# A change to a kernel

A Trainium2 kernel in Tile. Each change is traced through the code before it is run; then its result is given, and at the end why.

## The kernel

This version passes the check below. Parts that the changes do not touch are left out, as marked.

~~~python
from contextlib import ExitStack
import concourse.bass as bass
import concourse.tile as tile
from concourse import mybir
from concourse.masks import make_identity
from concourse._compat import with_exitstack
F32 = mybir.dt.float32
I32 = mybir.dt.int32
AF = mybir.ActivationFunctionType
ALU = mybir.AluOpType
AX = mybir.AxisListType
PSUM = bass.MemoryType.PSUM
P = 128
NEG = -1.0e30
EPS = 1e-5
@with_exitstack
def kernel_body(ctx: ExitStack, tc: tile.TileContext, a: dict, out: bass.AP):
    nc = tc.nc
    NB, S, D = a["x"].shape
    assert S == P
    T = NB * S
    KD = D // P
    H, HD = 16, 16
    HH = H // KD
    HQ = HH // 2
    VW = 2 * HD
    GB = 4
    NG = NB // GB
    GT = GB * S
    E0, F0 = a["L0_ffn_W2"].shape[0], a["L0_ffn_W2"].shape[1]
    E1, F1 = a["L1_ffn_W1"].shape[0], a["L1_ffn_W1"].shape[2]
# ... lines 32 to 38 stand in the diff
    LE = 2 * F0 * KD
    const = ctx.enter_context(tc.tile_pool(name="const", bufs=1))
    res = ctx.enter_context(tc.tile_pool(name="res", bufs=1))
    x0p = ExitStack()
    wp = ctx.enter_context(tc.tile_pool(name="wp", bufs=1))
    small = ctx.enter_context(tc.tile_pool(name="small", bufs=3))
# ... lines 45 to 53 left out
    x_sb = res.tile([P, NB, D], F32, name="x_sb")
    rsp, kvs = ExitStack(), ExitStack()
    rowp = rsp.enter_context(tc.tile_pool(name="rowp", bufs=2, side="right"))
    kvp = kvs.enter_context(tc.tile_pool(name="kvp", bufs=2, side="right"))
    xnp = x0p.enter_context(tc.tile_pool(name="xnp", bufs=1))
    w0p = x0p.enter_context(tc.tile_pool(name="w0p", bufs=1))
    at0 = ExitStack()
    ap0 = at0.enter_context(tc.tile_pool(name="at0", bufs=2))
    xnT = xnp.tile([P, KD, T], F32, name="xnT")
    def load_x(g):
        nc.sync.dma_start(
            x_sb[:, g * GB : (g + 1) * GB, :],
            a["x"][g * GB : (g + 1) * GB].rearrange("b p d -> p b d"),
        )
    def load_cols(name, shape, engine, pool=None):
        t = (pool or const).tile(shape, a[name].dtype, name=f"c_{name}", bufs=1)
        engine.dma_start(t, a[name])
        return t
    def load_row(name, n, engine, pool=None):
        t = (pool or const).tile([P, n], F32, name=f"r_{name}", bufs=1)
        engine.dma_start(t, a[name].rearrange("(o n) -> o n", o=1).broadcast_to([P, n]))
        return t
    def load_w(name, n, engine, pool=None):
# ... lines 77 to 123 stand in the diff
        half = heads[j * HQ * HD : (j + 1) * HQ * HD, :]
        nc.gpsimd.affine_select(
            out=half, in_=half, compare_op=ALU.is_ge, fill=0.0,
            base=0, pattern=[[-HD, HQ]], channel_multiplier=1,
        )
        nc.gpsimd.affine_select(
# ... lines 130 to 135 stand in the diff
        allow_small_or_imprecise_dtypes=True,
    )
    tri = const.tile([P, P], F32, name="tri")
    nc.gpsimd.memset(tri, 1.0)
    nc.gpsimd.affine_select(
        out=tri, in_=tri, compare_op=ALU.is_gt, fill=0.0,
        base=0, pattern=[[1, P]], channel_multiplier=-1,
    )
    ones = const.tile([P, P], F32, name="ones")
    nc.gpsimd.memset(ones, 1.0)
    tokid = const.tile([P, NB], I32, name="tokid")
    nc.gpsimd.iota(tokid, pattern=[[S, NB]], base=0, channel_multiplier=1)
    pidx0 = xnp.tile([P, NP0], F32, name="pidx0")
    nc.gpsimd.iota(
        pidx0, pattern=[[P, NP0]], base=0, channel_multiplier=0,
        allow_small_or_imprecise_dtypes=True,
    )
    low0 = xnp.tile([P, E0, E0], F32, name="low0")
    nc.gpsimd.memset(low0, 1.0)
    nc.gpsimd.affine_select(
        out=low0, in_=low0, compare_op=ALU.is_ge, fill=0.0,
        base=0, pattern=[[1, E0], [-1, E0]], channel_multiplier=0,
    )
    eidx = const.tile([P, E1], F32, name="eidx")
    nc.gpsimd.iota(
        eidx, pattern=[[1, E1]], base=0, channel_multiplier=0,
        allow_small_or_imprecise_dtypes=True,
    )
    ebase = const.tile([P, E1], F32, name="ebase")
    nc.gpsimd.iota(
        ebase, pattern=[[T, E1]], base=0, channel_multiplier=0,
        allow_small_or_imprecise_dtypes=True,
    )
    iidx = const.tile([P, NT1], F32, name="iidx")
    nc.gpsimd.iota(
        iidx, pattern=[[1, NT1]], base=0, channel_multiplier=0,
        allow_small_or_imprecise_dtypes=True,
    )
    low = const.tile([P, E1, E1], F32, name="low")
    nc.gpsimd.memset(low, 1.0)
    nc.gpsimd.affine_select(
# ... lines 177 to 202 stand in the diff
                xn = small.tile([P, D], F32, tag="xn", name=f"xn_{name}_{j}")
# ... lines 204 to 210 stand in the diff
                c = k * 2 + j
                nc.tensor.transpose(
                    pt[:, c * P : (c + 1) * P], xn[:, k * P : (k + 1) * P], ident
                )
        nc.scalar.copy(dst[:, :, off : off + 2 * P], pt.rearrange("p (k t) -> p k t", k=KD))
    def attention(layer, E, w, dispatch):
        rw = router_w[layer]
        groups = {}
        ap = None
        def load_kv(g):
            n = f"{layer}_{g}"
            cT = kvp.tile([P, KD, GT], F32, tag="cT", name=f"cT_{n}", bufs=1)
            nc.sync.dma_start(
                cT,
                a["ctxT"][:, g * GT : (g + 1) * GT].rearrange("(k p) t -> p k t", p=P),
            )
            if layer == 0:
                early(g)
            kT = kvp.tile([P, KD, GT], F32, tag="kT", name=f"kT_{n}")
            groups[g] = {"cT": cT, "kT": kT, "v": vz[g % 2]}
        def keys(g, m):
            cT, kT = groups[g]["cT"], groups[g]["kT"]
            ps = psum_o(f"psk_{layer}_{g}_{m}")
            for k in range(KD):
                nc.tensor.matmul(
                    ps, w["Wk"][:, k, m * P : (m + 1) * P], cT[:, k, :],
                    start=(k == 0), stop=(k == KD - 1),
                )
            nc.scalar.activation(kT[:, m, :], ps, AF.Identity, bias=w["bk"][:, m : m + 1])
        def vals(g, i):
            cT, v = groups[g]["cT"], groups[g]["v"]
            ps = psum_o(f"psv_{layer}_{g}_{i}")
            for j in range(2):
                for k in range(KD):
                    nc.tensor.matmul(
                        ps[:, j * D : (j + 1) * D],
                        cT[:, k, (i + j) * P : (i + j + 1) * P], w["Wv"][:, k, :],
                        start=(k == 0), stop=(k == KD - 1),
                    )
            nc.scalar.copy(
                v[:, i : i + 2].rearrange("p i (r x) (z d) -> p (i r) (x z) d", x=2, z=2)[
                    :, :, 0::3, :
                ],
# ... lines 254 to 259 stand in the diff
                    ps[:, :D], w["bv"][:, k : k + 1].broadcast_to([P, P]), w["Wo"][:, k, :],
                    start=(k == 0), stop=(k == KD - 1),
                )
            t = kvp.tile([P, D], F32, name=f"cy_{layer}", bufs=1)
            nc.vector.tensor_tensor(t, ps[:, :D], w["bo"], ALU.add)
            nc.vector.tensor_scalar(t, t, tgx[:, layer : layer + 1], None, ALU.mult)
            w["c"] = t
        def q_stats(g, i):
            if i == 0:
                groups[g]["nT"] = kvp.tile(
                    [P, KD, GT], F32, tag="nT", name=f"nT_{layer}_{g}", bufs=1
                )
            mv = small.tile([P, 2, 2], F32, tag="mvq", name=f"mvq_{layer}_{g}_{i}")
            groups[g]["mv", i] = mv
            for j in range(2):
                norm_stats(g * GB + i + j, mv, j)
        def q_turn(g, i):
            norm_turn(
                g * GB + i, groups[g]["mv", i], groups[g]["nT"], i * P, f"q{layer}_{g}_{i}"
            )
        def q_product(g, m):
            n = f"{layer}_{g}"
            if m == 0:
                groups[g]["qT"] = kvp.tile([P, KD, GT], F32, tag="qT", name=f"qT_{n}")
                if layer == 1:
                    mrow = kvp.tile([P, GT], F32, tag="mrow", name=f"mrow_{g}", bufs=1)
                    nc.sync.dma_start(
                        mrow,
                        mask_d[g * GB : (g + 1) * GB, :]
                        .rearrange("(o b) s -> o (b s)", o=1).broadcast_to([P, GT]),
                    )
                    groups[g]["mrow"] = mrow
            nT, qT = groups[g]["nT"], groups[g]["qT"]
            ps = psum_o(f"psq_{n}_{m}")
            for k in range(KD):
                nc.tensor.matmul(
                    ps, w["Wq"][:, k, m * P : (m + 1) * P], nT[:, k, :],
                    start=(k == 0), stop=(k == KD - 1),
                )
            bias = w["bq"][:, m : m + 1]
            if layer == 0:
                nc.vector.tensor_scalar(qT[:, m, :], ps, bias, QK_SCALE, ALU.add, ALU.mult)
            else:
# ... lines 303 to 325 stand in the diff
            b, m = units[u]
            cols = slice((b % GB) * P, (b % GB + 1) * P)
            kd = ap.tile([P, HQ, P], F32, tag="kd", name=f"kd_{layer}_{u}", bufs=3)
            nc.gpsimd.tensor_tensor(
                kd,
                groups[b // GB]["kT"][:, m, cols].unsqueeze(1).broadcast_to([P, HQ, P]),
                heads.unsqueeze(2).broadcast_to([P, HQ, P]),
                ALU.mult,
            )
            kds[u] = kd
        def scores(u):
            b, m = units[u]
            cols = slice((b % GB) * P, (b % GB + 1) * P)
            qT, kd = groups[b // GB]["qT"], kds.pop(u)
            ps = psum_a(f"pss_{layer}_{u}")
            if layer == 0:
                for j in range(2):
                    nc.tensor.matmul(
                        ps[:, j, :], ident_b, causal_b.unsqueeze(1).broadcast_to([P, HQ, P]),
# ... lines 345 to 353 left out
            mx = small.tile([P, HH], F32, tag="mx", name=f"mx_{layer}_{u}")
# ... lines 355 to 448 left out
        def route_product(b):
# ... lines 450 to 462 left out
            else:
                nc.vector.tensor_tensor(
                    lg, src, router_b.unsqueeze(1).broadcast_to([P, 2, E]), ALU.add
                )
        def route_send(g):
            rows, lg = routes.pop(g)
            return dispatch(g, lg, rows)
        def route(g, pool):
# ... lines 471 to 475 left out
        def run(pool, along, leave=False):
            nonlocal ap
            ap = pool
            NU = len(units)
            first, then, last = {}, {}, {}
            senders = {}
            def piece(g):
                if g not in senders:
                    senders[g] = route_send(g)
# ... lines 485 to 503 stand in the diff
                put(then, u + 3, turn_inverse, b)
                put(last, u + 3, scale, b)
                put(then, u + 4, output, b)
                g = b // GB
# ... lines 508 to 525 stand in the diff
                for fn, args in then.pop(u, []):
                    fn(*args)
                if u < NU:
                    exps(u)
                if 0 <= u - 3 < NU:
                    values(u - 3)
# ... lines 532 to 538 stand in the diff
            return small.tile(shp, F32, tag=f"{tag}{len(shp)}", name=f"{tag}_{name}", bufs=2)
        rk = rank[:, E0 - E :].unsqueeze(1).broadcast_to(shape)
        cur, found = sc, []
        for i in range(2):
# ... lines 543 to 545 left out
            nc.vector.tensor_tensor(hot, cur, m.unsqueeze(2).broadcast_to(shape), ALU.is_equal)
            nc.vector.tensor_tensor(hot, hot, rk, ALU.mult)
            first = tmp("first", [P, nb])
            nc.vector.tensor_reduce(first, hot, AX.X, ALU.max)
            nc.vector.tensor_tensor(hot, hot, first.unsqueeze(2).broadcast_to(shape), ALU.is_equal)
            found.append((hot, m))
            if i == 0:
                cur = tmp("rest")
                nc.vector.scalar_tensor_tensor(cur, hot, NEG, sc, ALU.mult, ALU.add)
        return found
    zero = xnp.tile([P, RW], F32, name="zero")
    nc.gpsimd.memset(zero, 0.0)
    nc.gpsimd.iota(
        zero[:, D : D + 1].bitcast(I32), pattern=[[0, 1]], base=T, channel_multiplier=1
    )
    xs = tc.dram_tile([E1 * T + P, RW], F32, name="xs")
# ... lines 562 to 569 stand in the diff
                zero[:, :D].unsqueeze(1).broadcast_to([P, NP0, D]),
            )
        elif g == 1:
            for e in range(0, E0, 4):
# ... lines 574 to 586 left out
        n = E1 * T // P // 8
        xz = xs.rearrange("(n p) w -> p n w", p=P)
        if g >= 2:
            for i in range((g - 2) * 4, (g - 1) * 4):
                m = n + (i == 7)
                nc.sync.dma_start(
                    xz[:, i * n : i * n + m, :], zero.unsqueeze(1).broadcast_to([P, m, RW])
                )
    st0 = {}
    for name in ("cnt0", "room0", "off0"):
        st0[name] = xnp.tile([P, E0], F32, name=name)
        nc.vector.memset(st0[name], 0.0)
    base0 = xnp.tile([P, 1], F32, name="base0")
    nc.vector.memset(base0, 0.0)
    seen0 = xnp.tile([P, NP0], F32, name="seen0")
# ... lines 602 to 604 left out
    def send0(g, sc, rows):
        shape = [P, GB, E0]
        row = lambda t: t.unsqueeze(1).broadcast_to(shape)
        def tmp(tag, shp, dt=F32):
            return xnp.tile(shp, dt, tag="z" + tag, name=f"z{tag}_{g}")
# ... lines 610 to 619 left out
        cnt, room, off = st0["cnt0"], st0["room0"], st0["off0"]
        for i in range(GB):
            nc.vector.tensor_tensor(at[:, i, :], ps[:, i * E0 : (i + 1) * E0], cnt, ALU.add)
            nc.vector.tensor_tensor(cnt, cnt, ps[:, n + i * E0 : n + (i + 1) * E0], ALU.add)
        yield
        ri = tmp("ri", [P, E0], I32)
        nc.vector.tensor_scalar(ri, cnt, float(P - 1), None, ALU.add)
        nc.vector.tensor_scalar(ri, ri, -P, None, ALU.bitwise_and)
        need = tmp("need", [P, E0])
        nc.vector.tensor_copy(need, ri)
        more = tmp("more", [P, E0])
        nc.vector.tensor_tensor(more, need, room, ALU.subtract)
        lo = tmp("lo", [P, E0, E0])
        nc.vector.tensor_tensor(lo, low0, more.unsqueeze(1).broadcast_to([P, E0, E0]), ALU.mult)
        end = tmp("end", [P, E0])
        nc.vector.tensor_reduce(end, lo, AX.X, ALU.add)
        nc.vector.tensor_scalar(end, end, base0, None, ALU.add)
        jump = tmp("jump", [P, E0])
        nc.vector.tensor_tensor(jump, end, need, ALU.subtract)
        nc.vector.tensor_tensor(jump, jump, off, ALU.subtract)
        past = tmp("past", shape)
        nc.vector.tensor_tensor(past, at, row(room), ALU.is_ge)
        nc.vector.tensor_tensor(past, past, row(jump), ALU.mult)
        nc.vector.tensor_tensor(at, at, row(off), ALU.add)
        nc.vector.tensor_tensor(at, at, past, ALU.add)
        to = tmp("to", [P, 2, GB])
        for c, h in enumerate((h1, h2)):
            nc.vector.tensor_tensor(past, at, h, ALU.mult)
# ... lines 648 to 655 stand in the diff
                    out_offset=bass.IndirectOffsetOnAxis(ap=to0[:, g, c, i : i + 1], axis=0),
                    in_=rows[i // 2][:, i % 2, :D], in_offset=None,
                )
                tc.declare_no_dep(ins.ins, group="sent0", reason="rows are distinct")
                tc.add_to_no_dep_group("sent0", ins.ins)
        yield
        nc.vector.tensor_copy(base0, end[:, E0 - 1 : E0])
        nc.vector.tensor_tensor(more, need, room, ALU.is_gt)
        nc.vector.tensor_tensor(more, more, jump, ALU.mult)
        nc.vector.tensor_tensor(off, off, more, ALU.add)
        nc.vector.tensor_copy(room, need)
        big = tmp("big", [P, NP0, E0])
        shape_b = [P, NP0, E0]
        nc.vector.tensor_tensor(
            big, pidx0.unsqueeze(2).broadcast_to(shape_b),
            end.unsqueeze(1).broadcast_to(shape_b), ALU.is_ge,
        )
        part = tmp("part", [P, NP0])
        nc.vector.tensor_reduce(part, big, AX.X, ALU.add)
        nc.vector.tensor_tensor(seen0, seen0, part, ALU.add)
        yield
        ex = tmp("ex", shape)
        nc.vector.tensor_tensor(ex, sc, s1.unsqueeze(2).broadcast_to(shape), ALU.subtract)
        nc.scalar.activation(ex, ex, AF.Exp)
        sm = tmp("sm", [P, GB])
        nc.vector.tensor_reduce(sm, ex, AX.X, ALU.add)
        nc.vector.reciprocal(sm, sm)
        nc.vector.tensor_scalar(gate0[:, g, 0, :], sm, tgf[:, 0:1], None, ALU.mult)
# ... lines 684 to 693 stand in the diff
    nc.vector.tensor_copy(ecol0, seen0)
    nc.vector.tensor_scalar(ecol0, ecol0, E0 - 1, 8, ALU.bitwise_and, ALU.logical_shift_left)
    assert E0 == 16 and D == 256
    BECAUSE = "made on the chip from counts, and held to the table's ends there"
    got0 = {}
    def gather0(t):
# ... lines 700 to 706 stand in the diff
            )
            got0[t, c] = y
    def add0(t):
        g, i = t // GB, t % GB
        for c in range(2):
            nc.vector.scalar_tensor_tensor(
                x_sb[:, t, :], got0.pop((t, c)), gate0[:, g, c, i : i + 1], x_sb[:, t, :],
                ALU.mult, ALU.add,
            )
    with tc.tile_pool(name="f0", bufs=2, reuse_waits="tile") as fp:
        def shared_up(tb):
            hT = fp.tile([P, 2, GT], F32, tag="xT0", name=f"hs_{tb}")
            for c in range(2):
                ps = psum_a(f"pu0_{tb}_{c}")
                for j in range(2):
                    col = (j * 2 + c) * P
                    for k in range(KD):
                        nc.tensor.matmul(
                            ps[:, j, :], ws1[:, k, col : col + P],
                            xnT[:, k, tb * GT : (tb + 1) * GT],
                            start=(k == 0), stop=(k == KD - 1),
                        )
                sg = fp.tile([P, GT], F32, tag="sg", name=f"sgs_{tb}_{c}", bufs=3)
                nc.scalar.activation(sg, ps[:, 1, :], AF.Silu)
                nc.vector.tensor_tensor(hT[:, c, :], ps[:, 0, :], sg, ALU.mult)
# ... lines 732 to 747 left out
        def fetch0(u):
            xg = fp.tile([P, UN, D], F32, tag="xg0", name=f"xg0_{u}", bufs=3)
# ... lines 750 to 788 left out
        def turn_h0(u, h):
            pt = psum_t(f"ht0_{u}")
            for j in range(UN):
                nc.tensor.transpose(pt[:, j * P : (j + 1) * P], h[:, j, :], ident)
            hT = fp.tile([P, UN, P], F32, tag="hT0", name=f"hT0_{u}")
            nc.scalar.copy(hT.rearrange("p j t -> p (j t)"), pt)
            return hT
        def down0(u, hT):
            y = fp.tile([P, UN, D], F32, tag="y0", name=f"y0_{u}")
            for i in range(0, UN, 2):
# ... lines 799 to 810 left out
            nc.sync.dma_start(
                yb0[u * UN * P : (u + 1) * UN * P, :].rearrange("(j p) d -> p j d", p=P), y
            )
        wait = None
        for tb in range(NG):
            s = shared_up(tb)
            if wait is not None:
                shared_down(*wait)
            wait = s
        shared_down(*wait)
# ... lines 821 to 829 stand in the diff
            if u + 2 < NU:
                got.append(fetch0(u + 2))
            h = up0(u, xT) if u < NU else None
            if u + 1 < NU:
                xT = turn_x0(u + 1, got.pop(0))
# ... lines 835 to 857 stand in the diff
    w1_sb = w1p.tile([P, E1 * WE], F32, name="w1_sb")
    xacc = tc.dram_tile([T + P, D], F32, name="xacc")
    tabp = ctx.enter_context(tc.tile_pool(name="tabp", bufs=1))
# ... lines 861 to 863 left out
    cnt = res.tile([P, NB + 1, E1], F32, name="cnt")
    nc.vector.memset(cnt[:, 0, :], 0.0)
    def send(g, sc, rows):
        shape = [P, GB, E1]
        row = lambda t: t.unsqueeze(1).broadcast_to(shape)
        def tmp(tag, shp, dt=F32):
            return small.tile(shp, dt, tag=tag, name=f"{tag}_{g}", bufs=2)
# ... lines 871 to 873 left out
        yield
# ... lines 875 to 879 left out
        for i in range(GB):
            b = g * GB + i
            nc.vector.tensor_tensor(
                cnt[:, b + 1, :], cnt[:, b, :], ps[:, n + i * E1 : n + (i + 1) * E1], ALU.add
            )
        at = tmp("at", shape)
        nc.vector.tensor_tensor(
            at, ps[:, :n].rearrange("p (b e) -> p b e", e=E1),
            cnt[:, g * GB : (g + 1) * GB, :], ALU.add,
        )
        yield
# ... lines 891 to 896 left out
        nc.vector.tensor_scalar(g1, g1, tgf[:, 1:2], None, ALU.mult)
        for j, r in enumerate(rows):
            half = slice(2 * j, 2 * j + 2)
            nc.vector.tensor_tensor(r[:, :, D + 2], ex[:, half], g1[:, half], ALU.mult)
# ... lines 901 to 906 left out
        to = tmp("to", [P, 2, GB])
        for c, h in enumerate((h1, h2)):
            nc.vector.tensor_tensor(pick, at, h, ALU.mult)
            nc.vector.tensor_reduce(to[:, c, :], pick, AX.X, ALU.add)
        toi = tmp("toi", [P, 2, GB], I32)
        nc.vector.tensor_copy(toi, to)
        nc.vector.tensor_tensor(pick, h1, row(eidx), ALU.mult)
        for j, r in enumerate(rows):
# ... lines 915 to 926 stand in the diff
                    in_=rows[i // 2][:, i % 2, :], in_offset=None,
# ... lines 928 to 933 stand in the diff
        nc.vector.tensor_tensor(lo, low, n.unsqueeze(1).broadcast_to([P, E1, E1]), ALU.mult)
        end = tabp.tile([P, E1], F32, name=f"end_{name}")
        nc.vector.tensor_reduce(end, lo, AX.X, ALU.add)
        return end
    def table(n, skip, count, name):
        shape = [P, count, E1]
        bi = lambda t: t.unsqueeze(2).broadcast_to(shape)
        be = lambda t: t.unsqueeze(1).broadcast_to(shape)
        idx = iidx[:, :count]
        end = cumulate(n, name)
        ra = tabp.tile([P, E1], F32, name=f"ra_{name}")
        nc.vector.tensor_tensor(ra, n, end, ALU.subtract)
        if skip is not None:
            nc.vector.tensor_tensor(ra, ra, skip, ALU.add)
        nc.vector.scalar_tensor_tensor(ra, ra, float(P), ebase, ALU.mult, ALU.add)
        big = tabp.tile([P, NT1 - NA, E1], F32, tag="big", name=f"big_{name}")[:, :count]
        nc.vector.tensor_tensor(big, bi(idx), be(end), ALU.is_ge)
        et = tabp.tile([P, count], F32, name=f"et_{name}")
        nc.vector.tensor_reduce(et, big, AX.X, ALU.add)
        hot = tabp.tile([P, count, E1], F32, name=f"hot_{name}")
        nc.vector.tensor_tensor(hot, bi(et), be(eidx), ALU.is_equal)
        row = tabp.tile([P, count], F32, name=f"row_{name}")
        nc.vector.tensor_tensor(big, hot, be(ra), ALU.mult)
        nc.vector.tensor_reduce(row, big, AX.X, ALU.add)
        nc.vector.scalar_tensor_tensor(row, idx, float(P), row, ALU.mult, ALU.add)
        none = tabp.tile([P, count], F32, name=f"none_{name}")
        nc.vector.tensor_scalar(none, et, float(E1), float(2 * E1 * T), ALU.is_ge, ALU.mult)
        nc.vector.tensor_tensor(row, row, none, ALU.add)
        nc.vector.tensor_scalar(row, row, float(E1 * T), None, ALU.min)
        row_i = tabp.tile([P, count], I32, name=f"rowi_{name}")
        nc.vector.tensor_copy(row_i, row)
# ... lines 965 to 976 stand in the diff
        nc.vector.tensor_scalar(fi, n, float(add), None, ALU.add)
        nc.vector.tensor_scalar(fi, fi, 7, None, ALU.arith_shift_right)
        nc.vector.tensor_copy(f, fi)
# ... lines 980 to 995 stand in the diff
        w2_sb.append(t.rearrange("p e d -> p (e d)"))
    for e in range(E1):
        nc.sync.dma_start(
# ... lines 999 to 1002 left out
    nc.sync.dma_start(
        b2_sb, a["L1_ffn_b2"].rearrange("(o e) d -> o (e d)", o=1).broadcast_to([P, E1 * D])
    )
    w2_sb = []
    for c in range(W2_EARLY):
        load_w2(c, w1p)
    dispatch1.append(send)
# ... lines 1010 to 1024 stand in the diff
    w2s = ExitStack()
    w2p = w2s.enter_context(tc.tile_pool(name="w2p", bufs=1, side="right", reuse_waits="tile"))
    def entry(i, k, eng, top):
        t, j = (tables[0][0], i) if i < NA else (tables[1], i - NA)
        return nc.values_load(
            t[k][0:1, j : j + 1], engines=[eng], min_val=0, max_val=top,
            skip_runtime_bounds_check_because=BECAUSE,
        )
    def of_tile(i, k):
        t, j = (tables[0][0], i) if i < NA else (tables[1], i - NA)
        return t[k][..., j : j + 1]
    def fetch(i):
        at = entry(i, 2, mybir.EngineType.SP, E1 * T)
        xg = fp.tile([P, RW], F32, tag="xg", name=f"xg_{i}", bufs=6)
        ins = nc.sync.dma_start(xg, xs[bass.ds(at, P), :])
        if i < NA:
            tc.add_to_no_dep_group("sent", ins.ins)
        return xg
    def gates(i, xg):
        gate = fp.tile([P, 2], F32, tag="gate", name=f"gate_{i}", bufs=4)
        nc.gpsimd.tensor_scalar(
            gate[:, 1:2], xg[:, D + 1 : D + 2], of_tile(i, 0), None, ALU.is_equal
        )
        nc.gpsimd.tensor_scalar(
            gate[:, 0:1], gate[:, 1:2], xg[:, D + 3 : D + 4], xg[:, D + 2 : D + 3],
            ALU.mult, ALU.add,
        )
        return gate
    def turn_x(i, xg):
        pt = psum_t(f"xt_{i}")
        for k in range(KD):
            nc.tensor.transpose(pt[:, k * P : (k + 1) * P], xg[:, k * P : (k + 1) * P], ident)
# ... lines 1057 to 1073 left out
    def turn_h(i, h):
        hT = fp.tile([P, FC1, P], F32, tag="hT", name=f"hT_{i}")
        for j in range(0, FC1, 4):
            pt = psum_t(f"ht_{i}_{j}")
            for c in range(4):
                nc.tensor.transpose(
                    pt[:, c * P : (c + 1) * P], h[:, (j + c) * P : (j + c + 1) * P], ident
# ... lines 1081 to 1089 left out
    def down1(i, hT, xg, gate):
# ... lines 1091 to 1093 left out
        for c in range(FC1):
            nc.tensor.matmul(
                po[:, :D], hT[:, c, :], w2_sb[c][:, bass.ds(e256, D)],
                start=(c == 0), stop=(c == FC1 - 1),
# ... lines 1098 to 1104 left out
        nc.gpsimd.indirect_dma_start(
            out=xacc,
            out_offset=bass.IndirectOffsetOnAxis(ap=xg[:, D : D + 1].bitcast(I32), axis=0),
# ... lines 1108 to 1113 stand in the diff
    xT = turn_x(0, xgs[0])
    hT = None
    for i in range(NT1 + 1):
        if i + 3 < NT1:
            xgs[i + 3] = fetch(i + 3)
# ... lines 1119 to 1125 stand in the diff
            xT = turn_x(i + 1, xgs[i + 1])
        if i > 0:
            down1(i - 1, hT, xgs.pop(i - 1), gs.pop(i - 1))
        hT = turn_h(i, h) if i < NT1 else None
    nc.sync.dma_start(out.rearrange("b p d -> (b p) d"), xacc[:T, :])
    w2s.close()
    rsp.close()
def _laid_out(i):
# ... lines 1134 to 1137 left out
    a["ctxT"] = n["ctx_1024"].reshape(-1, d).T
    a["mask"] = n["mask_BxS_ik0"].T
    for layer in range(2):
        for s in ("q", "k"):
            a[f"L{layer}_xattn_b{s}"] = n[f"L{layer}_xattn_b{s}"].reshape(-1, P).T
    for s in ("q", "k", "v", "o"):
        a[f"L1_xattn_W{s}"] = n[f"L1_xattn_W{s}"].T
    a["L0_ffn_Wg"] = n["L0_ffn_Wg"].T
    a["L1_ffn_b1"] = n["L1_ffn_b1"].reshape(-1, P).T
    return {k: np.ascontiguousarray(v) for k, v in a.items()}
def kernel(**inputs):
# ... lines 1149 to 1151 left out
    from concourse import mybir as _mybir
    from concourse.bass_utils import run_bass_kernel_spmd as _run
    nc = _bacc.Bacc("TRN2", target_bir_lowering=False, num_devices=1)
    shape = tuple(inputs["x"].shape)
    arrays, args = {}, {}
    for name, v in _laid_out(inputs).items():
        arrays[f"in_{name}_dram"] = v
        args[name] = nc.dram_tensor(
# ... lines 1160 to 1168 left out
~~~

## The check

Each version is built for the chip and then run in the instruction-level simulator with its race detector on. The run must end, and the outputs must be finite and agree with the reference within bounds. A version can fail by a data race, a semaphore race, a deadlock, NaN or inf, wrong values, a read of memory that it has not written, or a refusal by the build. The simulator fills memory that was never written with NaN and refuses most reads of bytes that still belong to an earlier tile. Tile gives a tile its slot at its first write; tiles of one tag take their slots in the order in which the code first writes them, while other ready work may be reordered; a deadlock over slots is found when the kernel is built.

## Change 1, to the kernel above

~~~diff
--- before.py
+++ after.py
@@ -32,7 +32,7 @@
     FC1 = F1 // P
     QK_SCALE = 0.25
     NT1 = 2 * T // P + E1 - 1
-    NA = (2 * (T - GT) - E1 * (P - 1) + P - 1) // P
+    NA = (2 * (T - 2 * GT) - E1 * (P - 1) + P - 1) // P
     RW = D + 4
     UN = 4
     NP0 = -(-(2 * T // P + E0 - 1) // UN) * UN
@@ -77,47 +77,32 @@
         t = (pool or wp).tile([P, KD, n], F32, name=f"w_{name}", bufs=1)
         engine.dma_start(t, a[name].rearrange("(k p) n -> p k n", p=P))
         return t
-    load_x(0)
     def load_attn(layer, eng, pool):
         pre = f"L{layer}_xattn_"
         w = {}
-        for s in ("k", "q", "v", "o"):
+        for s in ("k", "q"):
             w["W" + s] = load_w(pre + "W" + s, D, eng, pool)
-            if s in ("k", "q"):
-                w["b" + s] = load_cols(pre + "b" + s, [P, KD], eng, pool)
+        for s in ("k", "q"):
+            w["b" + s] = load_cols(pre + "b" + s, [P, KD], eng, pool)
+        for s in ("v", "o"):
+            w["W" + s] = load_w(pre + "W" + s, D, eng, pool)
         w["bv"] = pool.tile([P, KD], F32, name=f"c_{pre}bv", bufs=1)
         with nc.allow_non_contiguous_dma(reason="a column of 256"):
             eng.dma_start(w["bv"], a[pre + "bv"].rearrange("(k p) -> p k", p=P))
         w["bo"] = load_row(pre + "bo", D, eng, pool)
         return w
-    attn_w = [load_attn(0, nc.scalar, ap0), load_attn(1, nc.gpsimd, kvp)]
+    attn_w = [load_attn(0, nc.scalar, ap0), {}]
     gx = load_row("g_xattn", 2, nc.scalar)
     gf = load_row("g_ffn", 2, nc.scalar)
-    mask_i = load_cols("mask", [P, NB], nc.gpsimd)
-    router_w = [
-        load_w("L0_ffn_Wg", E0, nc.gpsimd),
-        load_w("L1_ffn_router_w", E1, nc.gpsimd),
-    ]
-    router_b = load_row("L1_ffn_router_b", E1, nc.gpsimd)
     xs0 = tc.dram_tile([NP0 * P, D], F32, name="xs0")
     yb0 = tc.dram_tile([NP0 * P, D], F32, name="yb0")
-    b1_sb = load_cols("L1_ffn_b1", [P, E1 * FC1], nc.gpsimd)
-    ws1 = load_w("L0_ffn_Ws1", 2 * D, nc.gpsimd, xnp)
-    ws2 = load_w("L0_ffn_Ws2", D, nc.gpsimd, xnp)
+    vz = [kvp.tile([P, GB, H, VW], F32, name=f"vz{i}", bufs=1) for i in range(2)]
+    for t in vz:
+        nc.vector.memset(t, 0.0)
     ident = const.tile([P, P], F32, name="ident")
     make_identity(nc, ident)
     expo = const.tile([P, 2], F32, name="expo")
     nc.gpsimd.memset(expo, -0.5)
-    causal = const.tile([P, P], F32, name="causal")
-    nc.gpsimd.memset(causal, 0.0)
-    nc.gpsimd.affine_select(
-        out=causal, in_=causal, compare_op=ALU.is_ge, fill=NEG,
-        base=0, pattern=[[-1, P]], channel_multiplier=1,
-    )
-    causal_b = const.tile([P, P], mybir.dt.bfloat16, name="causal_b")
-    nc.vector.tensor_copy(causal_b, causal)
-    ident_b = const.tile([P, P], mybir.dt.bfloat16, name="ident_b")
-    nc.vector.tensor_copy(ident_b, ident)
     heads = const.tile([P, HQ], F32, name="heads")
     nc.gpsimd.memset(heads, 1.0)
     for j in range(2):
@@ -130,6 +115,16 @@
             out=half, in_=half, compare_op=ALU.is_ge, fill=0.0,
             base=HD - 1, pattern=[[HD, HQ]], channel_multiplier=-1,
         )
+    causal = const.tile([P, P], F32, name="causal")
+    nc.gpsimd.memset(causal, 0.0)
+    nc.gpsimd.affine_select(
+        out=causal, in_=causal, compare_op=ALU.is_ge, fill=NEG,
+        base=0, pattern=[[-1, P]], channel_multiplier=1,
+    )
+    causal_b = const.tile([P, P], mybir.dt.bfloat16, name="causal_b")
+    nc.vector.tensor_copy(causal_b, causal)
+    ident_b = const.tile([P, P], mybir.dt.bfloat16, name="ident_b")
+    nc.vector.tensor_copy(ident_b, ident)
     rank = const.tile([P, E0], F32, name="rank")
     nc.gpsimd.iota(
         rank, pattern=[[-1, E0]], base=E0, channel_multiplier=0,
@@ -177,26 +172,31 @@
         out=low, in_=low, compare_op=ALU.is_ge, fill=0.0,
         base=0, pattern=[[1, E1], [-1, E1]], channel_multiplier=0,
     )
+    router_w = [
+        load_w("L0_ffn_Wg", E0, nc.gpsimd),
+        load_w("L1_ffn_router_w", E1, nc.gpsimd),
+    ]
+    router_b = load_row("L1_ffn_router_b", E1, nc.gpsimd)
+    b1_sb = load_cols("L1_ffn_b1", [P, E1 * FC1], nc.gpsimd)
+    ws1 = load_w("L0_ffn_Ws1", 2 * D, nc.gpsimd, xnp)
+    ws2 = load_w("L0_ffn_Ws2", D, nc.gpsimd, xnp)
     tgx = const.tile([P, 2], F32, name="tgx")
-    nc.scalar.activation(tgx, gx, AF.Tanh)
     tgf = const.tile([P, 2], F32, name="tgf")
-    nc.scalar.activation(tgf, gf, AF.Tanh)
-    qscale = const.tile([P, NB], F32, name="qscale")
-    nc.vector.tensor_scalar(qscale, mask_i, 0.0, QK_SCALE, ALU.not_equal, ALU.mult)
     mask_d = tc.dram_tile([NB, S], F32, name="mask_d")
-    with nc.allow_non_contiguous_dma(reason="2048 scales, once"):
-        nc.sync.dma_start(mask_d.rearrange("b s -> s b"), qscale)
-    vz = [kvp.tile([P, GB, H, VW], F32, name=f"vz{i}", bufs=1) for i in range(2)]
-    for t in vz:
-        nc.gpsimd.memset(t, 0.0)
+    def load_mask():
+        mask_i = load_cols("mask", [P, NB], nc.sync)
+        qscale = const.tile([P, NB], F32, name="qscale")
+        nc.vector.tensor_scalar(qscale, mask_i, 0.0, QK_SCALE, ALU.not_equal, ALU.mult)
+        with nc.allow_non_contiguous_dma(reason="2048 scales, once"):
+            nc.sync.dma_start(mask_d.rearrange("b s -> s b"), qscale)
     def norm_stats(b, mv, i):
         st = small.tile([P, 6], F32, tag="st", name=f"st_{b}")
         nc.vector.bn_stats(st, x_sb[:, b, :])
         nc.vector.bn_aggr(mv[:, i, :], st)
+        if i == 1:
+            nc.gpsimd.tensor_scalar(mv[:, :, 1], mv[:, :, 1], EPS, None, ALU.add)
+            nc.gpsimd.tensor_tensor(mv[:, :, 1], mv[:, :, 1], expo, ALU.pow)
     def norm_turn(b, mv, dst, off, name, rows=None):
-        rstd = small.tile([P, 2], F32, tag="rstd", name=f"rstd_{name}")
-        nc.gpsimd.tensor_scalar(rstd, mv[:, :, 1], EPS, None, ALU.add)
-        nc.gpsimd.tensor_tensor(rstd, rstd, expo, ALU.pow)
         pt = psum_t(f"nt_{name}")
         for j in range(2):
             if rows is None:
@@ -204,7 +204,7 @@
             else:
                 xn = rows[:, j, :D]
             nc.vector.tensor_scalar(
-                xn, x_sb[:, b + j, :], mv[:, j, 0:1], rstd[:, j : j + 1],
+                xn, x_sb[:, b + j, :], mv[:, j, 0:1], mv[:, j, 1:2],
                 ALU.subtract, ALU.mult,
             )
             for k in range(KD):
@@ -254,6 +254,9 @@
                 ps.rearrange("p (r x d) -> p r x d", x=2, d=HD),
             )
         def constant():
+            if layer == 0:
+                nc.scalar.activation(tgx, gx, AF.Tanh)
+                nc.scalar.activation(tgf, gf, AF.Tanh)
             ps = psum_o(f"bo_{layer}")
             for k in range(KD):
                 nc.tensor.matmul(
@@ -303,23 +306,11 @@
                 nc.vector.scalar_tensor_tensor(
                     qT[:, m, :], ps, bias, groups[g]["mrow"], ALU.add, ALU.mult
                 )
-            if m == KD - 1:
-                xg = x_sb[:, g * GB : (g + 1) * GB, :]
-                nc.gpsimd.tensor_tensor(
-                    xg, xg, w["c"].unsqueeze(1).broadcast_to([P, GB, D]), ALU.add
-                )
-        def prepare_kv(g):
-            load_kv(g)
-            for m in range(KD):
-                keys(g, m)
-            for i in range(0, GB, 2):
-                vals(g, i)
-        def prepare_q(g):
-            for i in range(0, GB, 2):
-                q_stats(g, i)
-                q_turn(g, i)
-            for m in range(KD):
-                q_product(g, m)
+        def add_constant(g):
+            xg = x_sb[:, g * GB : (g + 1) * GB, :]
+            nc.gpsimd.tensor_tensor(
+                xg, xg, w["c"].unsqueeze(1).broadcast_to([P, GB, D]), ALU.add
+            )
         kds, sc, mxs, pr, pTs, sums, av, rss, rTs, oTs = ({} for _ in range(10))
         units = [(b, m) for b in range(NB) for m in range(KD)]
         def spread(u):
@@ -485,19 +476,24 @@
                 next(senders[g], None)
             def put(where, u, fn, *args):
                 where.setdefault(u, []).append((fn, args))
+            if layer == 0:
+                for i in range(0, GB, 2):
+                    put(then, i // 2, vals, 0, i)
+                put(then, 2, constant)
+            put(last, 3, add_constant, 0)
             for g in range(1, NG):
                 u = (g - 1) * GB * KD
-                if g not in groups:
-                    put(first, u, load_kv, g)
-                    for m in range(KD):
-                        put(then, u + 1 + m, keys, g, m)
-                    for i in range(0, GB, 2):
-                        put(then, u + 3 + i // 2, vals, g, i)
+                put(first, u, load_kv, g)
+                for m in range(KD):
+                    put(then, u + 1 + m, keys, g, m)
+                for i in range(0, GB, 2):
+                    put(then, u + 3 + i // 2, vals, g, i)
                 for i in range(0, GB, 2):
                     put(last, u + i // 2, q_stats, g, i)
                     put(then, u + 2 + i // 2, q_turn, g, i)
                 for m in range(KD):
                     put(then, u + 5 + m, q_product, g, m)
+                put(last, u + 7, add_constant, g)
             for b in range(NB):
                 u = b * KD + KD - 1
                 put(last, u + 2, inverse, b)
@@ -508,18 +504,22 @@
                 if b % 2 and not (leave and g == NG - 1):
                     put(then, u + 5, route_turn, b - 1, ap)
                     put(then, u + 6, route_product, b - 1)
-                    if b % GB == GB - 1:
-                        for i in range(8):
+                    if b % GB == GB - 1 and g < NG - 2:
+                        for i in range(12):
                             put(last, u + 7 + i, piece, g)
+                    elif b % GB == GB - 1:
+                        for i in range(12):
+                            put(last, u + 6 + i, piece, g)
                 put(first, b * KD, along, b)
-            spread(0)
+            for u in range(2):
+                spread(u)
             u = 0
             while u < NU or first or then or last:
                 for fn, args in first.pop(u, []):
                     fn(*args)
                 if u < NU:
-                    if u + 1 < NU:
-                        spread(u + 1)
+                    if u + 2 < NU:
+                        spread(u + 2)
                     scores(u)
                 if 0 <= u - 2 < NU:
                     turn(u - 2)
@@ -532,7 +532,7 @@
                 for fn, args in last.pop(u, []):
                     fn(*args)
                 u += 1
-        return prepare_kv, prepare_q, run, route, constant
+        return load_kv, keys, vals, constant, q_stats, q_turn, q_product, run, route
     def top2(sc, E, name, nb=NB):
         shape = [P, nb, E]
         def tmp(tag, shp=shape):
@@ -562,8 +562,14 @@
     w1_0 = w0p.tile([P, E0 * LE], F32, name="w1_0")
     w2_0 = w0p.tile([P, E0 * D], F32, name="w2_0")
     def early(g):
+        if g == 0:
+            load_x(0)
         if g + 1 < NG:
             load_x(g + 1)
+        if g == 1:
+            load_mask()
+        if g == 2:
+            attn_w[1].update(load_attn(1, nc.sync, kvp))
         if g == 0:
             nc.sync.dma_start(
                 xs0.rearrange("(p r) w -> p r w", p=P),
@@ -648,8 +654,7 @@
             nc.vector.tensor_reduce(to[:, c, :], past, AX.X, ALU.add)
         nc.vector.tensor_copy(to0[:, g], to)
         for i in range(GB):
-            if i % 2 == 0:
-                yield
+            yield
             for c in range(2):
                 ins = nc.gpsimd.indirect_dma_start(
                     out=xs0,
@@ -684,10 +689,16 @@
         nc.vector.tensor_tensor(ex, ex, h2, ALU.mult)
         nc.vector.tensor_reduce(sm, ex, AX.X, ALU.add)
         nc.vector.tensor_tensor(gate0[:, g, 1, :], sm, gate0[:, g, 0, :], ALU.mult)
-    kv, q, run, _, constant = attention(0, E0, attn_w[0], send0)
-    kv(0)
-    constant()
-    q(0)
+    load_kv, keys, _, _, q_stats, q_turn, q_product, run, _ = attention(0, E0, attn_w[0], send0)
+    load_kv(0)
+    for m in range(KD):
+        keys(0, m)
+    for i in range(0, GB, 2):
+        q_stats(0, i)
+    for i in range(0, GB, 2):
+        q_turn(0, i)
+    for m in range(KD):
+        q_product(0, m)
     run(ap0, lambda b: None)
     at0.close()
     ecol0 = xnp.tile([P, NP0], I32, name="ecol0")
@@ -700,7 +711,11 @@
         g, i = t // GB, t % GB
         rows = min(2 * GT * (g + 1) + (E0 - 1) * P, NP0 * P)
         for c in range(2):
-            y = kvp.tile([P, D], F32, tag="yg", name=f"yg_{t}_{c}", bufs=4)
+            if g < NG - 1:
+                n = (t * 2 + c) % (KD * T // D)
+                y = xnT.rearrange("p k (n d) -> p (k n) d", d=D)[:, n, :]
+            else:
+                y = kvp.tile([P, D], F32, tag="yg", name=f"yg_{t}_{c}", bufs=4)
             nc.gpsimd.indirect_dma_start(
                 out=y, out_offset=None, in_=yb0[:rows, :],
                 in_offset=bass.IndirectOffsetOnAxis(ap=to0[:, g, c, i : i + 1], axis=0),
@@ -821,9 +836,26 @@
         NU = NP0 // UN
         dispatch1 = []
         got = [fetch0(0), fetch0(1)]
-        kv, q, run, route1, constant = attention(1, E1, attn_w[1], lambda *z: dispatch1[0](*z))
-        kv(0)
+        load_kv, keys, vals, constant, q_stats, q_turn, q_product, run, route1 = attention(
+            1, E1, attn_w[1], lambda *z: dispatch1[0](*z)
+        )
+        load_kv(0)
+        for m in range(KD):
+            keys(0, m)
+        for i in range(0, GB, 2):
+            vals(0, i)
         constant()
+        extra = {}
+        for g in range(NG - 1):
+            last = -(-(2 * GT * (g + 1) + (E0 - 1) * P) // (UN * P))
+            for i in range(GB):
+                extra.setdefault(last, []).append((gather0, g * GB + i))
+                extra.setdefault(min(last + 2 + i // 2, NU), []).append((add0, g * GB + i))
+            if g == 0:
+                for i in range(2):
+                    extra.setdefault(last + 3 + i, []).append((q_stats, 0, 2 * i))
+                    extra.setdefault(last + 4 + i, []).append((q_turn, 0, 2 * i))
+                    extra.setdefault(last + 6, []).append((q_product, 0, i))
         xT = turn_x0(0, got.pop(0))
         hTs = None
         for u in range(NU + 1):
@@ -835,23 +867,9 @@
             if hTs is not None:
                 down0(u - 1, hTs)
             hTs = turn_h0(u, h) if u < NU else None
-            for g in range(NG):
-                last = -(-(2 * GT * (g + 1) + (E0 - 1) * P) // (UN * P))
-                t = g * GB
-                if u == last + 1:
-                    add0(t)
-                    add0(t + 1)
-                    gather0(t + 2)
-                    gather0(t + 3)
-                if u == last + 2:
-                    add0(t + 2)
-                    add0(t + 3)
-                    if g == 0:
-                        q(0)
-                if u == last:
-                    gather0(t)
-                    gather0(t + 1)
-        kv(1)
+            for fn, *args in extra.pop(u, []):
+                fn(*args)
+        assert not extra
     x0p.close()
     w1p = ctx.enter_context(tc.tile_pool(name="w1p", bufs=1, reuse_waits="tile"))
     WE = KD * F1
@@ -915,12 +933,8 @@
             nc.vector.tensor_reduce(
                 r[:, :, D + 1], pick[:, 2 * j : 2 * j + 2, :], AX.X, ALU.add
             )
-        if g == NG - 2:
+        for i in range(GB):
             yield
-            tables.append(full_tiles(cnt[:, (NG - 1) * GB, :]))
-        for i in range(GB):
-            if i % 2 == 0:
-                yield
             for c in range(2):
                 ins = nc.gpsimd.indirect_dma_start(
                     out=xs, out_offset=bass.IndirectOffsetOnAxis(ap=toi[:, c, i : i + 1], axis=0),
@@ -928,6 +942,9 @@
                 )
                 tc.declare_no_dep(ins.ins, group="sent", reason="rows are distinct")
                 tc.add_to_no_dep_group("sent", ins.ins)
+        if g == NG - 3:
+            yield
+            yield from full_tiles(cnt[:, (NG - 2) * GB, :])
     tables = []
     def cumulate(n, name):
         lo = tabp.tile([P, E1, E1], F32, tag="lo", name=f"lo_{name}")
@@ -965,12 +982,12 @@
         col_i = tabp.tile([P, count], I32, name=f"coli_{name}")
         nc.vector.tensor_scalar(col_i, et, float(E1 - 1), float(WE), ALU.min, ALU.mult)
         bT = tabp.tile([P, FC1, count], F32, name=f"bT_{name}")
-        b1v = b1_sb.rearrange("p (e c) -> p c e", c=FC1)
-        for c in range(FC1):
-            big = tabp.tile([P, NT1 - NA, E1], F32, tag="bb", name=f"bb_{name}_{c}")[:, :count]
+        def biases(c):
+            big = tabp.tile([P, NT1 - NA, E1], F32, tag="big", name=f"bb_{name}_{c}")[:, :count]
+            b1v = b1_sb.rearrange("p (e c) -> p c e", c=FC1)
             nc.vector.tensor_tensor(big, hot, be(b1v[:, c, :]), ALU.mult)
             nc.vector.tensor_reduce(bT[:, c, :], big, AX.X, ALU.add)
-        return et, col_i, row_i, bT, end
+        return (et, col_i, row_i, bT, end), biases
     def tiles_of(n, add, name):
         f = tabp.tile([P, E1], F32, name=f"tf_{name}")
         fi = tabp.tile([P, E1], I32, name=f"ti_{name}")
@@ -980,16 +997,23 @@
         return f
     def full_tiles(n):
         full = tiles_of(n, 0, "a")
-        t = table(full, None, NA, "a")
+        t, biases = table(full, None, NA, "a")
         used = tabp.tile([P, E1], F32, name="used")
         nc.vector.tensor_tensor(used, full, t[-1], ALU.subtract)
         nc.vector.tensor_scalar(used, used, float(NA), 0.0, ALU.add, ALU.max)
         nc.vector.tensor_tensor(used, used, full, ALU.min)
-        return t, used
+        tables.append((t, used))
+        for c in range(FC1):
+            if c % 2 == 0:
+                yield
+            biases(c)
     def rest_tiles(used):
         n = tiles_of(cnt[:, NB, :], P - 1, "b")
         nc.vector.tensor_tensor(n, n, used, ALU.subtract)
-        return table(n, used, NT1 - NA, "b")
+        t, biases = table(n, used, NT1 - NA, "b")
+        for c in range(FC1):
+            biases(c)
+        tables.append(t)
     def load_w2(c, pool):
         t = pool.tile([P, E1, D], F32, name=f"w2_sb{c}")
         nc.sync.dma_start(t, a["L1_ffn_W2"][:, c * P : (c + 1) * P, :].rearrange("e p d -> p e d"))
@@ -1010,15 +1034,17 @@
     def start_sum(b):
         nc.sync.dma_start(xacc[b * P : (b + 1) * P, :], x_sb[:, b, :])
     def beside(b):
-        if b < GB:
-            add0(NB - GB + b)
-        if b < GB // 2:
-            gather0(NB - GB // 2 + b)
+        n = NB - GB
+        if b == 0:
+            gather0(n)
+            gather0(n + 1)
+        if 1 <= b <= GB:
+            add0(n + b - 1)
+            if b + 1 < GB:
+                gather0(n + b + 1)
         if b >= 3:
             start_sum(b - 3)
     run(ap1, beside, leave=True)
-    for b in range(NB - 3, NB):
-        start_sum(b)
     at1.close()
     kvs.close()
     fp = ctx.enter_context(tc.tile_pool(name="f1", bufs=2, reuse_waits="tile"))
@@ -1108,6 +1134,8 @@
             in_=y, in_offset=None, compute_op=ALU.add,
         )
     xgs = {i: fetch(i) for i in range(3)}
+    for b in range(NB - 3, NB):
+        start_sum(b)
     for c in range(W2_EARLY, FC1):
         load_w2(c, w2p)
     gs = {0: gates(0, xgs[0])}
@@ -1119,7 +1147,7 @@
         if i + 4 == NA:
             with tc.high_priority():
                 route1(NG - 1, fp)
-                tables.append(rest_tiles(tables[0][1]))
+                rest_tiles(tables[0][1])
         h = up1(i, xT) if i < NT1 else None
         if i + 1 < NT1:
             gs[i + 1] = gates(i + 1, xgs[i + 1])
~~~

### Trace

1. The hunks in order.
- `NA` counts from `T - 2 * GT`; sizes the `tabp` tables.
- Loads regrouped: `load_x(0)`, `load_mask()` and layer-1 weights (now `nc.sync`) move into `early`; `vz` memset moves to VectorE; `causal`, router, `ws1`, `ws2` traced later.
- `rstd` is dropped; `norm_stats` writes it in place into `mv[:, :, 1]` when `i == 1`.
- `tgx`, `tgf` are written inside `constant()` for layer 0.
- `add_constant` split from `q_product`; `run` reschedules `vals`, `constant`, `load_kv`, `piece`; `spread` runs two ahead (tag `kd`, bufs=3).
- `send0` and `send` yield once per `i`.
- `gather0` writes into views of `xnT` for g < NG-1; tag `yg` only for the last group.
- The f0 loop uses the `extra` schedule; `kv(1)` removed.
- `full_tiles` is a generator called at g = NG-3; `biases` shares tag `big`.
- `beside` rescheduled; the last three `start_sum` move after `fetch`.

2. Sizes. `reason="2048 scales, once"` gives T = 2048, NB = 16, NG = 4, GT = 512; D = 256 gives KD = 2, 32 attention units. E0 = 16: NP0 = ceil(47/4)*4 = 48, f0 NU = 12. E1 is not printed; `n = E1 * T // P // 8` with eight chunks fits E1 = 8, taken here: NT1 = 39, old NA = (3072-1016+127)//128 = 17, new NA = (2048-1016+127)//128 = 9, NT1-NA = 30.

3. First writes of moved names. `load_kv(0)` calls `early(0)`, which traces `load_x(0)` before `q_stats(0, 0)`. `load_kv(1)` at u = 0 writes `mask_d`; `load_kv(2)` at u = 8 fills `attn_w[1]`, long before `attention(1, ...)` receives that dict. Layer 0: `vals(0,0)` at then 0, `vals(0,2)` at then 1, `values(0)` at u = 3. `constant` at then 2 writes `tgx` before its own read and sets `w["c"]`; `add_constant(0)` follows at last 3. `tgf` is first read in `send0`, from u = 14. Each read has its writer ahead of it.

4. `mv` in place. Is the power applied twice? `q_stats` calls `norm_stats` with j = 0, 1 on a fresh `mv`, so once, after both variances exist. The route caller sits in lines 355 to 448, left out. Tag `mvq`, bufs=3: the prologue holds two tiles; in `run`, group g writes at u, u+1 and reads at u+2, u+3, so two are live. The two GpSimd instructions touch the same partitions and Tile tracks the tile.

5. `add_constant` placement. It must follow `q_turn(g)` and precede the first `output` of the group. Group 1: `q_turn` at then 2, 3; add at last 7; `output(4)` at u = 9+4 = 13. Group 0: add at last 3, `output(0)` at 5, `route_turn(0)` at 8. In layer 1, `q_turn(0)` ran in the f0 loop. Both orders hold.

6. Tag `kd`, bufs=3. At trip u, `spread(u+2)` is traced while kd[u] and kd[u+1] are unread: three live. It takes the slot of kd[u-1], read by `scores(u-1)` earlier. Exactly three slots suffice; last trip u = 29 writes kd[31].

7. Pieces. Group g ends at b = 4g+3, u = 8g+7. Groups 0, 1: pieces at 14..25 and 22..33. Groups 2, 3: 29..40 and 37..48; the first shares trip u+6 with `route_product`, but `then` runs before `last`. Is 12 enough? `send0` shows 2+4+2 yields plus any in lines 610 to 619; the old budget of 8 bounded the old yields at 7, so new ≤ 9 yields, 10 calls. `send` at g = 1: 2 printed, 4, 1, and FC1/2 in `full_tiles`; with FC1 = 8 that is 11 yields, 12 calls, exactly the budget; FC1 is not printed, and lines 871 to 879 are left out.

8. Do consecutive `send0` generators interleave their state? With one hidden yield, g = 0 runs its state update (`off`, `room`, `base0`) at call 9, u = 22, and gates at u = 23. Group 1 starts at u = 22, listed after group 0 in `last`, and reads `room` at its third call. With no hidden yield everything is one trip earlier. Group 1 to 2: start 22, update at 30 at the latest, gates 31; group 2 starts at 29 and its `room` segment falls at 31 (or 30 against an update at 29). The update precedes the read. The concern is top2 tags with bufs=2: group 2's top2 at u = 29 is traced while group 1's `h2`, `s1` are read at u = 30 or 31.

9. That concern, by count. Tag `hot` gets two tiles per `top2` call (i = 0, 1) if the tag on hidden lines 543 to 545 does not carry i; with bufs=2, group 2's tiles at u = 29 would need slots whose last readers (`ex, ex, h2`) are traced at u = 30/31. Slots are assigned at scheduling, so group 2's write would be held until group 1's gate segment runs. Does that segment depend on group 2? It writes `zex`, `zsm` and reads `sc`, `s1`, `h2` of group 1; its tags are first written in group order. Group 1's update segment reads `need`, `jump`, `end` of group 1; `cnt` is changed by group 2 only after its top2. No cycle shows, since other ready work may be reordered. The old code had no such overlap (8 pieces, 8 apart), so this remains the least certain place.

10. `gather0` into `xnT`. The view is [P, 16, 256]; n = (2t+c) % 16. `last` = ceil(2944/512) = 6, 8, 10. Gathers of g = 0 at u = 6 use n 0..7, adds at 8, 8, 9, 9; g = 1 at u = 8 uses 8..15, adds at 10, 11; g = 2 at u = 10 reuses 0..7 after the adds at 8, 9; its adds at min(12,12), min(13,12) = 12. `shared_up` read `xnT` before the loop. At u = 6 `down0(5)` has written rows below 3072 ≥ 2944; at u = 10, rows 4992 ≤ 5120. All adds precede `x0p.close()`. `q_stats(0,0)` at 9 follows adds 0..3; `q_turn` 10, 11; `q_product` 12. `extra` empties.

11. `beside`, tag `yg` bufs=4: b = 0 fills four tiles; b = 1 adds 12, then gathers 14; b = 2 adds 13, gathers 15; adds end at b = 4 (u = 8). `q_stats(3)` is at u = 16. `rows` = min(6016, 6144). `start_sum(13..15)` precedes the first `down1`.

12. Tables. After groups 0, 1: 2048 rows over 8 experts give at least 9 full tiles, matching NA; those fetches read rows scattered earlier, kept apart from later scatters by distinct rows. `tables[1]` is appended at i = 5, before `fetch(9)` at i = 6. `route1(3)` runs in the same trip, before the append; `rowp` holds as before. Tag `big`: each tile's readers finish before the next write. Tag `big` grows by 256 bytes, offset by dropping `bb`; the total cannot be formed.

13. Forecast. No printed line gives a fault. The riskiest new access is the indirect write into `xnT` with slot reuse at u = 10, closed by `add0` at `last + 2 + i // 2`; next are the bufs=2 overlap of step 9 and the piece budget of step 7. A pass is expected.

Verdict before the run: it passes the check (chance of passing: 66 in 100).

### Result

The version passed the check.

## Why change 1 passed

A near version read memory that it had not written, or went out of bounds:

~~~text
RuntimeError: Attempt to read data for sbuf tensor nT_1_0_3740 (id: 549) accessed memory that's potentially conflicting with
  - nT_0_3_1319 (line 272, id: 251)
~~~

From that version to this one:

~~~diff
--- before.py
+++ after.py
@@ -856,5 +856,5 @@
                     extra.setdefault(last + 3 + i, []).append((q_stats, 0, 2 * i))
                     extra.setdefault(last + 4 + i, []).append((q_turn, 0, 2 * i))
-                    extra.setdefault(last + 5 + i, []).append((q_product, 0, i))
+                    extra.setdefault(last + 6, []).append((q_product, 0, i))
         xT = turn_x0(0, got.pop(0))
         hTs = None
~~~

The tightest place is the layer-1 query work for group 0, which the change spreads over the f0 loop through `extra`. For g = 0, `last` = ceil(2944/512) = 6, so `q_stats` runs at trips 9 and 10 and `q_turn` at 10 and 11. Each `q_turn` fills 256 columns of `nT` (`off : off + 2 * P`, with `off` 0 and 256). Each `q_product` reads `nT[:, k, :]`, all 512 columns.

The rule comes from the code: both turns must be traced before either product. `extra.setdefault(last + 6, []).append((q_product, 0, i))` puts both products at trip 12, after both turns, and 12 = NU is the loop's last trip.

The near version used `last + 5 + i`, so `q_product(0, 0)` fell at trip 11. It was appended during i = 0, ahead of `q_turn(0, 2)`, appended to the same list during i = 1. The matmul read columns 256 to 511 before their write. Tag `nT` has `bufs=1`, so those bytes still belonged to layer 0's last tile, as the message says: `nT_1_0` conflicting with `nT_0_3`. The message does not name the reading instruction, but the matmul in `q_product` is the only printed reader of `nT`, and the one line that differs moves it. On a chip it would likely read stale values (not run).

The trace in hindsight. The forecast was right. Step 10 decided it: "`q_turn` 10, 11; `q_product` 12" is correct, though step 13 ranked the `xnT` reuse as riskiest and omitted the `nT` ordering.

Step 7 is false in "`send0` shows 2+4+2 yields": the printed code has one yield before the scatter loop, four in it and two after it, seven in all. Its bound of 9 yields and 10 calls holds, because the gate code follows the last yield. Step 8 carries the miscount: with one hidden yield, group 0's state update is call 8 at u = 21 and its gates are at u = 22, not call 9 at u = 22 and u = 23. The update still precedes the next group's read of `room`.

Steps 2 and 12 rested on a guessed E1 = 8, step 7 on FC1 = 8, and steps 4, 8 and 9 on left-out lines. The pass settles, for the simulator, the piece budget and the top2 `bufs=2` overlap.

To carry over. When a serial routine is split into calls scheduled by trip number, list each trip's calls in append order and check that every partial writer of a tile precedes the first reader of the whole tile, including ties within one trip.
